# A change to a kernel

A Trainium2 kernel in raw Bass. Each change is traced through the code before it is run; then its result is given, and at the end why.

## The inputs

From the reference program:

~~~python
kernel_name = 'mk_flamingo_gated_d1_seqx_r8_33a254'
~~~

The reference program's inputs, by name, type and shape:

~~~text
x: float32 [16, 128, 256]
ctx_2048: float32 [16, 128, 256]
g_xattn: float32 [1]
g_ffn: float32 [1]
L0_xattn_ssm_kernel: float32 [16, 256]
L0_xattn_D: float32 [16]
L0_ffn_Wg: float32 [256, 8]
L0_ffn_W1: float32 [8, 256, 352]
L0_ffn_W3: float32 [8, 256, 352]
L0_ffn_W2: float32 [8, 352, 256]
L0_ffn_sw1: float32 [256, 352]
L0_ffn_sw3: float32 [256, 352]
L0_ffn_sw2: float32 [352, 256]
~~~

## The kernel

This version passes the check below. Parts that the changes do not touch are left out, as marked.

~~~python
from contextlib import ExitStack
import concourse.bass as bass
from concourse import mybir
F32 = mybir.dt.float32
F32R = mybir.dt.float32r
I32 = mybir.dt.int32
ALU = mybir.AluOpType
ACT = mybir.ActivationFunctionType
AX_X = mybir.AxisListType.X
P = 128
B, CH, L = 16, 128, 256
DH = 8
H = CH // DH
BLK = L // P
NG = 4
GB = B // NG
PL = BLK * GB
NPL = 36
KVH = NPL * PL
QPL = 12
CW = QPL * PL
E, HID, CAP = 8, 352, B * CH // 8
KPAD = L + P - 1
HC = (0, 128, HID - 128)
AGAIN = 2 * 128 - HC[2]
GUW, DW = 2 * 2 * HID, 3 * L
ROW = L + 2
EPS = 1e-5
UNITS = H // 2
CONV = NG * UNITS
XRING, BRING = 3, 3
F0_SLOT = 17
OUT_OF_RANGE = 4096.0
SHARED_USES = 31
SLOTS = F0_SLOT + SHARED_USES
SPLIT_SLOTS = {0: 12, 1: 18}
WIDE_USES = CONV + 2 - F0_SLOT
SGS = 3
LAG = 2
PRODS = 3
POOL_UNITS = (1, 3, 5)
def by_pool(s):
    return s % UNITS in POOL_UNITS
def pool_slots(s):
    return sum(by_pool(k) for k in range(s + 1))
def wait_products(eng, s, by_dve, by_gpsimd):
    if by_pool(s):
        eng.wait_ge(by_gpsimd, pool_slots(s))
    else:
        eng.wait_ge(by_dve, s + 1 - pool_slots(s))
STEPS = {
    "ln1_stats": 0, "ln1_scale": 1, "ln1_apply": 2, "turn_q": 4,
    "residual": 2, "ln2_stats": 3, "ln2_scale": 4, "ln2_apply": 5, "turn_xT": 6, "logits": 7,
    "exp": 7, "places": 9, "gate": 9, "scatter": 10,
}
PREPARING = ("ln1_stats", "ln1_scale", "ln1_apply", "turn_q")
def due(step, s):
    g, late = divmod(s - STEPS[step], UNITS)
    g += 1 if step in PREPARING else -1
    low = 1 if step in PREPARING else 0
    return g if late == 0 and low <= g < NG else -1
def kv_due(s):
    g, u = divmod(s, UNITS)
    return (g + 1, u // 2) if u % 2 == 0 and g + 1 < NG else (-1, 0)
def transposing_uses():
    uses = [("q", 0, 0), ("q", 0, 1)]
    for s in range(SLOTS):
        for what, step, parts in (("r", "residual", 2), ("q", "turn_q", 2), ("xT", "turn_xT", 2),
                                  ("logits", "logits", 1), ("pos", "places", 1)):
            if due(step, s) >= 0:
                uses += [(what, due(step, s), k) for k in range(parts)]
    uses += [("xe", e, 0) for e in range(E)]
    return uses
TP = transposing_uses()
TP_AT = {use: n for n, use in enumerate(TP)}
BY_ACT = {"q": True, "xT": False, "xe": False, "r": False, "logits": False, "pos": False}
def feed_forward_uses():
    uses = []
    for n in range(16):
        uses += [("gu", n, 0), ("gu", n, 1)]
        if n > 0:
            uses += [("y", n - 1, 0)]
        uses += [("gu", n, 2)]
    return uses + [("y", 15, 0)]
FU = feed_forward_uses()
FU_AT = {use: n for n, use in enumerate(FU)}
GU_SEQ = [use for use in FU if use[0] == "gu"]
GU_NUM = {use: n for n, use in enumerate(GU_SEQ)}
def rounding_due(n):
    if n == len(FU) - 1:
        return len(GU_SEQ) - 1
    return GU_NUM[FU[n]] - 1 if FU[n][0] == "gu" else -1
def weight_set(blk):
    return max(0, blk - 7)
def build(nc, x, ctxt, kpad, skip_d, g_x, g_f, wg, w1, w3, w2, sw1, sw3, sw2, out):
    xd = nc.dram_tensor("xd_scratch", (E * CAP, ROW), F32, kind="Internal").ap()
    base = nc.dram_tensor("base_scratch", (B * CH, L), F32, kind="Internal").ap()
    out_rows = out.rearrange("b c l -> (b c) l")
    with ExitStack() as ctx:
        def sb(name, shape, dt=F32):
            return ctx.enter_context(nc.sbuf_tensor(name, shape, dt))
        def sem(name):
            return ctx.enter_context(nc.semaphore(name))
        x_sb = sb("x_sb", [P, B, L])
        ct = sb("ct", [P, 2, H * CW])
        toep = sb("toep", [P, H, L])
        kv = sb("kv", [P, 2, H * KVH])
        qr = sb("qr", [P, 2, H * QPL * PL])
        prod = sb("prod", [P, PRODS, 2 * 512])
        r_sb = sb("r_sb", [P, 2, H * 64])
        zs = sb("zs", [P, 2, 2 * KVH])
        xn = sb("xn", [P, GB, L])
        xrow = sb("xrow", [P, 2, GB, ROW])
        xTh = sb("xTh", [P, 2, 2, GB * P], F32R)
# ... lines 115 to 117 left out
        wgl = sb("wgl", [P, 2, E], F32R)
        w_gu = sb("w_gu", [P, GUW])
        w_d = sb("w_d", [P, DW])
        wh_gu = sb("wh_gu", [P, 2, GUW], F32R)
        wl_gu = sb("wl_gu", [P, 2, GUW], F32R)
        wh_d = sb("wh_d", [P, 2, DW], F32R)
        wl_d = sb("wl_d", [P, 2, DW], F32R)
        sg = sb("sg", [P, SGS, 256])
        hTh = sb("hTh", [P, 2, 3, 256], F32R)
        hTl = sb("hTl", [P, 2, 3, 256], F32R)
# ... lines 128 to 134 left out
        ident = sb("ident", [P, P])
# ... lines 136 to 155 left out
        slotf = sb("slotf", [P, GB])
        dest = sb("dest", [P, B], I32)
        zeros = xrow[:, 1, :, :].rearrange("p b n -> p (b n)")
        after, o = kv[:, 0, :], 0
        xe = after[:, o:o + XRING * 2 * ROW].rearrange("p (i t n) -> p i t n", i=XRING, t=2)
        o += XRING * 2 * ROW
        bg = after[:, o:o + BRING * 2 * L].rearrange("p (i t n) -> p i t n", i=BRING, t=2)
        o += BRING * 2 * L
        fin = after[:, o:o + 4 * L].rearrange("p (i t n) -> p i t n", i=2, t=2)
        w_gu2, w_d2 = kv[:, 1, 0:GUW], kv[:, 1, GUW:GUW + DW]
        tok = sb("tok", [P, E, 2], I32)
        tv = sb("tv", [P, 2])
        z = [ctx.enter_context(nc.psum_tensor(f"z{i}", [P, 2, 512], F32)) for i in range(2)]
        fb = [ctx.enter_context(nc.psum_tensor(f"fb{i}", [P, 512], F32)) for i in range(2)]
        tp = [ctx.enter_context(nc.psum_tensor(f"tp{i}", [P, 512], F32)) for i in range(2)]
# ... lines 171 to 178 left out
        w_high = sem("w_high")
# ... lines 180 to 192 left out
        xrow_done = sem("xrow_done")
        q_done = sem("q_done")
        z_ready = sem("z_ready")
        prods = sem("prods")
        zs_done = sem("zs_done")
        prods_pool = sem("prods_pool")
        reduced = sem("reduced")
        tp_ready = sem("tp_ready")
        tp_free_act = sem("tp_free_act")
        tp_free_dve = sem("tp_free_dve")
# ... lines 203 to 221 left out
        stored = [sem(f"stored{i}") for i in range(2)]
        def view(t, off, dims, parts=P):
            a = t[:]
            row = a.ap[0][0]
            return bass.AP(a.tensor, a.offset + off, [[row, parts], *dims])
        def tp_wait(eng, n):
            if n >= 2:
                by_act = BY_ACT[TP[n - 2][0]]
                count = sum(BY_ACT[TP[k][0]] == by_act for k in range(n - 1))
                eng.wait_ge(tp_free_act if by_act else tp_free_dve, count)
        def f_bank(n):
            if n < WIDE_USES:
                return fb[n % 2][:, :], n - 2
            m = n - WIDE_USES + WIDE_USES % 2
            k = m % 6
            bank = fb[k][:, :] if k < 2 else z[(k - 2) // 2][:, k % 2, :]
            if m < 2:
                return bank, n - 2
            return bank, (n - 6 if m >= 6 else None)
        def plain(ap):
            return ap.bitcast(F32)
        def as_loaded(w):
            if w >= 2 and w % 2 == 0:
                return w_gu2, w_d2, weights_in[1], 64 * (w // 2)
            return w_gu[:, :], w_d[:, :], weights_in[0], 64 * ((w + 1) // 2 + 1)
        def turned(n):
            return sum(use[0] in ("xT", "xe") for use in TP[:n + 1])
        def wait_high(eng, w, part):
            eng.wait_ge(w_high, 2 * w + part + 1)
        def weights_split(eng, w):
            eng.wait_ge(w_low_dve, 2 * w + 2)
            eng.wait_ge(w_low_pool, w + 1)
        norms = [("ln1", 0)]
        for s in range(SLOTS):
            norms += [(what, due(what + "_stats", s)) for what in ("ln1", "ln2") if due(what + "_stats", s) >= 0]
        NORM_AT = {what: n for n, what in enumerate(norms)}
        def norm_read(eng, n):
            what, g = norms[n]
            eng.wait_ge(xn_done if what == "ln1" else xrow_done, g + 1)
        def load_rows(sp, e):
            if e == 0:
                for i in range(2):
                    sp.wait_ge(scattered[i], 16 * B // 2)
            if e >= XRING:
                sp.wait_ge(tp_ready, TP_AT[("xe", e - XRING, 0)] + 1)
                sp.wait_ge(tok_done, e - XRING + 1)
                sp.wait_ge(f_free, FU_AT[("y", 8 + e - XRING, 0)] + 1)
            sp.dma_start(xe[:, e % XRING, :, :],
                         xd[e * CAP:(e + 1) * CAP, :].rearrange("(t p) n -> p t n", p=P)).then_inc(xe_in[e % XRING], 16)
        def kv_planes(g, c, o, a, dims_kv, dims_ct):
            return (view(kv, (g % 2) * H * KVH + 4 * c * KVH + o, [[KVH, 4], *dims_kv]),
                    view(ct, (g % 2) * H * CW + 4 * c * CW + a, [[CW, 4], *dims_ct]))
        def kv_products(eng, g, c, first, done):
            n = 4 - first
            dst, left = kv_planes(g, c, 64 * first, 0, [[64, n], [1, 64]], [[0, n], [1, 64]])
            _, right = kv_planes(g, c, 0, PL * first, [], [[PL, n], [1, 64]])
            eng.tensor_tensor(dst, left, right, ALU.mult)
            dst, left = kv_planes(g, c, 256, 0, [[1, 32]], [[1, 32]])
            _, right = kv_planes(g, c, 0, 32, [], [[1, 32]])
            eng.tensor_tensor(dst, left, right, ALU.mult).then_inc(done, 1)
        def kv_place_free(eng, g):
            eng.wait_ge(ctx_in[g], 16)
            if g >= 2:
                eng.wait_ge(z_ready, UNITS * (g - 1))
        def multiply(eng, s, src, zc, stride):
            g, u = divmod(s, UNITS)
            q0 = (g % 2) * H * CW + 2 * u * CW
            p0 = (s % PRODS) * 1024
            def mul(o, zo, qo, od, zd, qd):
                return eng.tensor_tensor(view(prod, p0 + o, [[512, 2], *od]), view(src, zc + zo, [[stride, 2], *zd]),
                                         view(qr, q0 + qo, [[CW, 2], *qd]), ALU.mult)
            mul(0, 0, 0, [[64, 4], [1, 64]], [[64, 4], [1, 64]], [[PL, 4], [1, 64]])
            mul(256, 256, 32, [[32, 2], [1, 32]], [[0, 2], [1, 32]], [[32, 2], [1, 32]])
            mul(320 + 8, 64, 0, [[72, 2], [1, 64]], [[64, 2], [1, 64]], [[0, 2], [1, 64]])
            mul(448 + 24, 192, 0, [[1, 40]], [[1, 40]], [[1, 40]])
            return mul(320, 192 + 40, 40, [[72, 3], [1, 8]], [[8, 3], [1, 8]], [[8, 3], [1, 8]])
        block = ctx.enter_context(nc.Block())
        @block.sync
        def _(sp):
            def load_ctx(g):
                if g >= 2:
                    sp.wait_ge(kv_pool, 4 * (g - 2) + 3)
                    sp.wait_ge(kv_square, 4 * (g - 2) + 3)
                    if g == 2:
                        sp.wait_ge(kv_dve, 1)
                sp.dma_start(ct[:, g % 2, :], ctxt[g]).then_inc(ctx_in[g], 16)
            def load_x(g):
                sp.dma_start(x_sb[:, GB * g:GB * (g + 1), :],
                             x[GB * g:GB * (g + 1)].rearrange("b c l -> c b l")).then_inc(x_in[g], 16)
            def load_toeplitz(k):
                src = bass.AP(kpad.tensor, kpad.offset + 4 * k * KPAD, [[1, P], [KPAD, 4], [1, L]])
                sp.dma_start(toep[:, 4 * k:4 * k + 4, :], src).then_inc(toep_in[k], 16)
            def load_weights(w):
                if w == 2:
                    sp.wait_ge(z_ready, CONV)
                elif w >= 1:
                    weights_split(sp, max(0, w - 2))
                a1, a3, a2 = (sw1, sw3, sw2) if w == 0 else (w1[w - 1], w3[w - 1], w2[w - 1])
                gu, down, done, _ = as_loaded(w)
                for m, a in ((0, a1), (1, a3)):
                    sp.dma_start(gu[:, m * 2 * HID:(m + 1) * 2 * HID].rearrange("p (k n) -> p k n", k=2),
                                 a.rearrange("(k p) n -> p k n", p=P)).then_inc(done, 16)
                sp.dma_start(down[:, 0:2 * L].rearrange("p (k n) -> p k n", k=2),
                             a2[0:256, :].rearrange("(k p) n -> p k n", p=P)).then_inc(done, 16)
                sp.dma_start(down[AGAIN:P, 2 * L:3 * L], a2[256:HID, :]).then_inc(done, 16)
# ... lines 327 to 366 left out
        def _(pool):
            linked = [0]
            def chain(ins):
                linked[0] += 1
                ins.then_inc(plink, 1)
                pool.wait_ge(plink, linked[0])
            def scale_and_bias(n):
                pool.wait_ge(stats_done, n + 1)
                if n >= 1:
                    norm_read(pool, n - 1)
                chain(pool.tensor_tensor(rstd[:, :], veps[:, :], mhalf[:, :], ALU.pow))
                pool.tensor_tensor(nbias[:, :], mneg[:, :], rstd[:, :], ALU.mult).then_inc(rstd_done, 1)
# ... lines 379 to 382 left out
            pool.affine_select(out=anti[:, :], in_=anti[:, :], compare_op=ALU.not_equal, fill=1.0, base=1 - P,
                               pattern=[[1, P]], channel_multiplier=1).then_inc(pool_consts, 1)
            pool.wait_ge(dve_consts, 5)
            kv_place_free(pool, 0)
            kv_products(pool, 0, 1, 1, kv_pool)
            scale_and_bias(0)
            for c in range(2, 4):
# ... lines 390 to 392 left out
            pool.iota(ebase[:, :, :], pattern=[[0, GB], [CAP, E]], base=0, channel_multiplier=0,
                      allow_small_or_imprecise_dtypes=True).then_inc(pool_consts, 1)
            pool.iota(prio[:, :, :], pattern=[[0, GB], [-1, E]], base=E, channel_multiplier=0,
                      allow_small_or_imprecise_dtypes=True).then_inc(pool_consts, 1)
            def split_up(w):
                wait_high(pool, w, 0)
                up = slice(2 * HID, 4 * HID)
                pool.tensor_tensor(wl_gu[:, w % 2, up], as_loaded(w)[0][:, up], plain(wh_gu[:, w % 2, up]),
                                   ALU.subtract).then_inc(w_low_pool, 1)
            for s in range(SLOTS):
                for what in ("ln1", "ln2"):
                    if due(what + "_scale", s) >= 0:
                        scale_and_bias(NORM_AT[(what, due(what + "_scale", s))])
                if s < CONV and by_pool(s):
                    k = pool_slots(s)
                    pool.wait_ge(zs_done, k)
                    pool.wait_ge(q_done, s // UNITS + 1)
                    if s >= PRODS:
                        pool.wait_ge(reduced, s - PRODS + 1)
                    multiply(pool, s, zs, ((k - 1) % 2) * 2 * KVH, KVH).then_inc(prods_pool, 1)
                g, c = kv_due(s)
                if g >= 0:
                    kv_place_free(pool, g)
                    kv_products(pool, g, c, 1, kv_pool)
                if s == CONV:
                    pool.wait_ge(z_ready, CONV)
                    pool.memset(bg[:, :, :, :], 0.0).then_inc(pool_consts, 1)
                    pool.memset(w_d2[0:AGAIN, 2 * L:3 * L], 0.0).then_inc(pool_consts, 1)
                g = due("scatter", s)
                if g >= 0:
                    if g == 0:
# ... lines 424 to 426 left out
                    pool.iota(xrow[:, g % 2, :, L + 1:L + 2], pattern=[[P, GB], [1, 1]], base=1 + g * GB * P,
                              channel_multiplier=1, allow_small_or_imprecise_dtypes=True).then_inc(numbered, 1)
                    pool.wait_ge(numbered, g + 1)
                    pool.wait_ge(dest_done, g + 1)
# ... lines 431 to 439 left out
            def gather(e):
# ... lines 441 to 446 left out
                for t in range(2):
                    pool.indirect_dma_start(
                        out=bg[:, e % BRING, t, :], out_offset=None, in_=base,
                        in_offset=bass.IndirectOffsetOnAxis(ap=tok[:, e, t:t + 1], axis=0),
                        bounds_check=B * CH - 1, oob_is_err=False).then_inc(gathered[e % BRING], 16)
            split_up(2)
            gather(0)
# ... lines 454 to 465 left out
        def _(act):
            def normalise(n, dst, free):
                what, g = norms[n]
                act.wait_ge(rstd_done, n + 1)
                free()
                for b in range(GB):
                    last = act.activation(dst(b), x_sb[:, GB * g + b, :], ACT.Identity,
                                          bias=nbias[:, b:b + 1], scale=rstd[:, b:b + 1])
                last.then_inc(xn_done if what == "ln1" else xrow_done, 1)
            def norm1(g):
                def free():
                    if g >= 1:
                        act.wait_ge(tp_ready, TP_AT[("q", g - 1, 1)] + 1)
                normalise(NORM_AT[("ln1", g)], lambda b: xn[:, b, :], free)
            def norm2(g):
                def free():
                    if g == 1:
                        act.wait_ge(xd_zeroed, 16 * 4)
                    if g >= 2:
                        act.wait_ge(scattered[g % 2], 16 * GB)
                normalise(NORM_AT[("ln2", g)], lambda b: xrow[:, g % 2, b, 0:L], free)
            def squares(g, c):
                kv_place_free(act, g)
                dst, src = kv_planes(g, c, 0, 0, [[1, 64]], [[1, 64]])
                act.activation(dst, src, ACT.Square).then_inc(kv_square, 1)
            def z_copy(s):
                k = pool_slots(s)
                act.wait_ge(z_ready, s + 1)
                if k > 2:
                    act.wait_ge(prods_pool, k - 2)
                act.activation(view(zs, ((k - 1) % 2) * 2 * KVH, [[KVH, 2], [1, KVH]]),
                               z[s % 2][:, :, 0:KVH], ACT.Copy).then_inc(zs_done, 1)
            def q_copy(g):
                o = (g % 2) * H * QPL * PL
                if g >= 2:
                    act.wait_ge(prods_pool, pool_slots(UNITS * (g - 1) - 1))
                    act.wait_ge(prods, UNITS * (g - 1) - pool_slots(UNITS * (g - 1) - 1))
                for k in range(BLK):
                    n = TP_AT[("q", g, k)]
                    act.wait_ge(tp_ready, n + 1)
                    act.activation(view(qr, o + GB * k, [[QPL * PL, H], [PL, DH], [1, GB]]),
                                   view(tp[n % 2], 0, [[DH, H], [1, DH], [P, GB]]),
                                   ACT.Copy).then_inc(tp_free_act, 1)
                act.wait_ge(tp_free_act, sum(BY_ACT[k[0]] for k in TP[:TP_AT[("q", g, 1)] + 1]))
                act.activation(view(qr, o + DH * PL, [[QPL * PL, H], [1, 4 * PL]]),
                               view(qr, o, [[QPL * PL, H], [1, 4 * PL]]), ACT.Copy).then_inc(q_done, 1)
            def xT_high(g):
                if g >= 2:
                    act.wait_ge(f_ready, FU_AT[("gu", 2 * (g - 2) + 1, 2)] + 1)
                for k in range(2):
                    n = TP_AT[("xT", g, k)]
                    act.wait_ge(tp_ready, n + 1)
                    act.activation(xTh[:, g % 2, k, :], tp[n % 2][:, :], ACT.Copy).then_inc(x_high, 1)
            def exponentials(g):
                act.wait_ge(shifted, g + 1)
                if g >= 1:
                    act.wait_ge(gate_done, g)
                act.activation(ex[:, :, :], sh[:, :, :], ACT.Exp).then_inc(exp_done, 1)
            def silu(n):
                kind, blk, c = FU[n]
                if kind != "gu":
                    return
                k = GU_NUM[FU[n]]
                act.wait_ge(f_ready, n + 1)
                if k >= SGS:
                    act.wait_ge(h_low, k - SGS + 1)
                bank, _ = f_bank(n)
                act.activation(sg[:, k % SGS, :], bank[:, 0:256], ACT.Silu).then_inc(silu_done, 1)
            def hidden_high(n):
                k = rounding_due(n)
                if k < 0:
                    return
                _, blk, c = GU_SEQ[k]
                act.wait_ge(f_free, FU_AT[GU_SEQ[k]] + 1)
                if blk >= 2:
                    act.wait_ge(f_ready, FU_AT[("y", blk - 2, 0)] + 1)
                act.activation(hTh[:, blk % 2, c, :], sg[:, k % SGS, :], ACT.Copy).then_inc(h_high, 1)
            def xe_high(e):
                n = TP_AT[("xe", e, 0)]
                act.wait_ge(tp_ready, n + 1)
                act.wait_ge(f_ready, FU_AT[("gu", (5, 7)[e] if e < 2 else 8 + e - 2, 2)] + 1)
                act.activation(xTh[:, e % 2, :, 0:CAP], tp[n % 2][:, :].rearrange("p (k n) -> p k n", k=2),
                               ACT.Copy).then_inc(x_high, 1)
            def weights_high(w, part):
                i = w % 2
                gu, down, done, count = as_loaded(w)
                if part == 0:
                    act.wait_ge(done, count)
                elif w == 2:
                    act.wait_ge(pool_consts, 7)
                if w >= 2:
                    before = w + 7 - 2
                    act.wait_ge(f_ready, FU_AT[("gu", before, 2) if part == 0 else ("y", before, 0)] + 1)
                src, dst = ((gu, wh_gu), (down, wh_d))[part]
                act.activation(dst[:, i, :], src, ACT.Copy).then_inc(w_high, 1)
            act.wait_ge(small_in, 16 * 4)
            act.activation(tg[:, :], gates[:, :], ACT.Tanh).then_inc(tanh_done, 1)
            act.activation(wgh[:, :, :], wg_sb[:, :, :], ACT.Copy).then_inc(wg_high, 1)
            norm1(0)
            for c in range(1, 4):
                squares(0, c)
            q_copy(0)
            for s in range(SLOTS):
                if s < CONV and by_pool(s):
                    z_copy(s)
                if s >= F0_SLOT:
                    silu(s - F0_SLOT)
                    hidden_high(s - F0_SLOT)
# ... lines 574 to 602 left out
        def _(dve):
            linked = [0]
            def chain(ins):
                linked[0] += 1
                ins.then_inc(link, 1)
                dve.wait_ge(link, linked[0])
            def norm_stats(n):
# ... lines 610 to 618 left out
                dve.tensor_scalar(veps[:, :], mv[:, :, 1], EPS, None, ALU.add)
                dve.tensor_scalar(mneg[:, :], mv[:, :, 0], -1.0, None, ALU.mult).then_inc(stats_done, 1)
            def products(s):
                dve.wait_ge(z_ready, s + 1)
                dve.wait_ge(q_done, s // UNITS + 1)
                if s >= PRODS:
                    dve.wait_ge(reduced, s - PRODS + 1)
                multiply(dve, s, z[s % 2], 0, 512).then_inc(prods, 1)
            def add_terms(s):
                g, u = divmod(s, UNITS)
                wait_products(dve, s, prods, prods_pool)
                if g >= 2 and u == 0:
                    dve.wait_ge(tp_ready, TP_AT[("r", g - 2, 1)] + 1)
                o = (g % 2) * H * 64 + 2 * u * 64
                dve.tensor_reduce(view(r_sb, o, [[64, 2], [1, 64]]),
                                  view(prod, (s % PRODS) * 1024, [[512, 2], [1, 64], [64, 8]]),
                                  AX_X, ALU.add).then_inc(reduced, 1)
            def first_residual(g):
                for k in range(2):
                    n = TP_AT[("r", g, k)]
                    dve.wait_ge(tp_ready, n + 1)
                    if g == 0 and k == 0:
                        dve.wait_ge(tanh_done, 1)
                    xb = x_sb[:, GB * g + 2 * k:GB * g + 2 * k + 2, :].rearrange("p b l -> p (b l)")
                    ins = dve.scalar_tensor_tensor(out=xb, in0=tp[n % 2][:, :], scalar=tg[:, 0:1], in1=xb,
                                                   op0=ALU.mult, op1=ALU.add)
                    ins.then_inc(tp_free_dve, 1)
                dve.wait_ge(tp_free_dve, sum(not BY_ACT[k[0]] for k in TP[:n + 1]))
            def bcast(t):
                return view(t, 0, [[1, GB], [0, E]])
            def choose(g):
                n = TP_AT[("logits", g, 0)]
                lg = view(tp[n % 2], 0, [[E, GB], [1, E]])
                dve.wait_ge(tp_ready, n + 1)
                if g == 0:
                    dve.wait_ge(pool_consts, 5)
# ... lines 655 to 658 left out
                dve.wait_ge(shifted, g + 1)
                dve.tensor_scalar(eq[:, :, :], sh[:, :, :], 0.0, None, ALU.is_equal).then_inc(tp_free_dve, 1)
                dve.wait_ge(tp_free_dve, sum(not BY_ACT[k[0]] for k in TP[:n + 1]))
                chain(dve.tensor_tensor(t1[:, :, :], eq[:, :, :], prio[:, :, :], ALU.mult))
                chain(dve.tensor_reduce(ms[:, :], t1[:, :, :], AX_X, ALU.max))
# ... lines 664 to 681 left out
            def slot_of_token(g):
                n = TP_AT[("pos", g, 0)]
                pos = view(tp[n % 2], 0, [[E, GB], [1, E]])
                dve.wait_ge(tp_ready, n + 1)
                chain(dve.tensor_scalar(t1[:, :, :], pos, float(CAP), OUT_OF_RANGE, ALU.is_ge, ALU.mult))
                ins = dve.tensor_tensor(t2[:, :, :], pos, t1[:, :, :], ALU.add)
                ins.then_inc(tp_free_dve, 1)
                dve.wait_ge(tp_free_dve, sum(not BY_ACT[k[0]] for k in TP[:n + 1]))
                chain(dve.tensor_tensor(t3[:, :, :], t2[:, :, :], ebase[:, :, :], ALU.add))
                chain(dve.tensor_tensor(t2[:, :, :], t3[:, :, :], oh[:, GB * g:GB * (g + 1), :], ALU.mult))
                chain(dve.tensor_reduce(slotf[:, :], t2[:, :, :], AX_X, ALU.add))
                dve.tensor_copy(dest[:, GB * g:GB * (g + 1)], slotf[:, :]).then_inc(dest_done, 1)
            def feed_forward(n):
                kind, blk, c = FU[n]
                bank, _ = f_bank(n)
                if kind == "gu":
                    k = GU_NUM[FU[n]]
                    dve.wait_ge(silu_done, k + 1)
                    dve.tensor_tensor(sg[:, k % SGS, :], bank[:, 256:512], sg[:, k % SGS, :],
                                      ALU.mult).then_inc(f_free, 1)
                elif blk < 8:
                    dve.wait_ge(f_ready, n + 1)
                    xb = x_sb[:, 2 * blk:2 * blk + 2, :].rearrange("p b l -> p (b l)")
                    dve.scalar_tensor_tensor(out=xb, in0=bank, scalar=tg[:, 1:2], in1=xb,
                                             op0=ALU.mult, op1=ALU.add).then_inc(f_free, 1)
                else:
                    e = blk - 8
                    dve.wait_ge(f_ready, n + 1)
                    dve.wait_ge(gathered[e % BRING], 32 * (e // BRING + 1))
                    if e >= 2:
                        dve.wait_ge(stored[e % 2], 32 * (e // 2))
                    for t in range(2):
                        ins = dve.scalar_tensor_tensor(
                            out=fin[:, e % 2, t, :], in0=bank[:, t * L:(t + 1) * L],
                            scalar=xe[:, e % XRING, t, L:L + 1], in1=bg[:, e % BRING, t, :],
                            op0=ALU.mult, op1=ALU.add)
                    ins.then_inc(f_free, 1)
            def turned_low(what, g, k, place):
                n = TP_AT[(what, g, k)]
                dve.wait_ge(x_high, turned(n))
                if what == "xT":
                    src, high, low = tp[n % 2][:, :], xTh[:, place, k, :], xTl[:, place, k, :]
                else:
                    src = tp[n % 2][:, :].rearrange("p (k n) -> p k n", k=2)
                    high, low = xTh[:, place, :, 0:CAP], xTl[:, place, :, 0:CAP]
                dve.tensor_tensor(low, src, plain(high), ALU.subtract).then_inc(tp_free_dve, 1)
            def hidden_low(n):
                k = rounding_due(n)
                if k < 0:
                    return
                _, blk, c = GU_SEQ[k]
                dve.wait_ge(h_high, k + 1)
                if blk >= 2:
                    dve.wait_ge(f_ready, FU_AT[("y", blk - 2, 0)] + 1)
                dve.tensor_tensor(hTl[:, blk % 2, c, :], sg[:, k % SGS, :], plain(hTh[:, blk % 2, c, :]),
                                  ALU.subtract).then_inc(h_low, 1)
            def weights_low(w, part):
                wait_high(dve, w, part)
                i = w % 2
                gu, down, _, _ = as_loaded(w)
                raw, high, low, cols = ((gu, wh_gu, wl_gu, slice(0, 2 * HID)), (down, wh_d, wl_d, slice(0, DW)))[part]
                dve.tensor_tensor(low[:, i, cols], raw[:, cols], plain(high[:, i, cols]),
                                  ALU.subtract).then_inc(w_low_dve, 1)
            def tokens_of_slots(e):
                dve.wait_ge(xe_in[e % XRING], 16 * (e // XRING + 1))
                v = xe[:, e % XRING, :, L + 1]
                chain(dve.tensor_scalar(tv[:, :], v, 0.0, OUT_OF_RANGE, ALU.is_equal, ALU.mult))
                ins = dve.scalar_tensor_tensor(out=tok[:, e, :], in0=tv[:, :], scalar=-1.0, in1=v,
                                               op0=ALU.add, op1=ALU.add)
                ins.then_inc(tok_done, 1)
                dve.wait_ge(tok_done, e + 1)
# ... lines 753 to 758 left out
            def add_skip(k):
                dve.wait_ge(toep_in[k], 16)
                for h in range(4 * k, 4 * k + 4):
                    dve.scalar_tensor_tensor(out=toep[:, h, 0:P], in0=anti[:, :], scalar=d_bc[:, h:h + 1],
                                             in1=toep[:, h, 0:P], op0=ALU.mult, op1=ALU.add).then_inc(diag_added, 1)
            dve.wait_ge(ctx_first, 16)
            kv_products(dve, 0, 0, 0, kv_dve)
# ... lines 766 to 771 left out
            dve.wait_ge(wg_high, 1)
            dve.tensor_tensor(wgl[:, :, :], wg_sb[:, :, :], plain(wgh[:, :, :]), ALU.subtract).then_inc(wg_low, 1)
            for s in range(SLOTS):
                if s < CONV and not by_pool(s):
                    products(s)
                if LAG <= s < CONV + LAG:
                    add_terms(s - LAG)
                if s >= F0_SLOT:
                    feed_forward(s - F0_SLOT)
                    hidden_low(s - F0_SLOT)
# ... lines 782 to 819 left out
        def _(pe):
            def convolve(s):
# ... lines 822 to 828 left out
                if g == 0:
                    pe.wait_ge(diag_added, 2 * u + 2)
                if s >= 2:
                    wait_products(pe, s - 2, prods, zs_done)
                for k in range(2):
                    h = 2 * u + k
                    o = (g % 2) * H * KVH + h * KVH
                    pe.matmul(view(z[s % 2], k * 512 + GB, [[PL, NPL], [1, GB]]), toep[:, h, P:2 * P],
                              view(kv, o, [[PL, NPL], [1, GB]]), start=True, stop=False,
                              skip_group_check=True)
                    mm = pe.matmul(z[s % 2][:, k, 0:KVH], toep[:, h, 0:P], view(kv, o, [[1, KVH]]),
                                   start=False, stop=True, skip_group_check=True)
                mm.then_inc(z_ready, 1)
            def turn_q(g):
                pe.wait_ge(xn_done, g + 1)
                for k in range(BLK):
                    n = TP_AT[("q", g, k)]
                    tp_wait(pe, n)
                    for b in range(GB):
                        mm = pe.transpose(tp[n % 2][:, b * P:(b + 1) * P], xn[:, b, k * P:(k + 1) * P], ident[:, :])
                    mm.then_inc(tp_ready, 1)
            def turn_r(g):
                pe.wait_ge(reduced, UNITS * (g + 1))
                for k in range(2):
                    n = TP_AT[("r", g, k)]
                    tp_wait(pe, n)
                    for j in range(2 * BLK):
                        b, blk = 2 * k + j // BLK, j % BLK
                        src = view(r_sb, (g % 2) * H * 64 + blk * GB + b, [[PL, CH]])
                        mm = pe.transpose(tp[n % 2][:, j * P:(j + 1) * P], src, ident[:, :])
                    mm.then_inc(tp_ready, 1)
            def turn_xT(g):
                pe.wait_ge(xrow_done, g + 1)
                for k in range(2):
                    n = TP_AT[("xT", g, k)]
                    tp_wait(pe, n)
                    for b in range(GB):
                        mm = pe.transpose(tp[n % 2][:, b * P:(b + 1) * P],
                                          xrow[:, g % 2, b, k * P:(k + 1) * P], ident[:, :])
                    mm.then_inc(tp_ready, 1)
            def wait_xT(g):
                pe.wait_ge(tp_free_dve, sum(not BY_ACT[k[0]] for k in TP[:TP_AT[("xT", g, 1)] + 1]))
            def logits(g):
                n = TP_AT[("logits", g, 0)]
                tp_wait(pe, n)
                wait_xT(g)
                if g == 0:
                    pe.wait_ge(wg_low, 1)
                for b in range(GB):
                    for k in range(2):
                        for j, (xt, wt) in enumerate(((xTh, wgh), (xTh, wgl), (xTl, wgh))):
                            mm = pe.matmul(tp[n % 2][:, b * E:(b + 1) * E], xt[:, g % 2, k, b * P:(b + 1) * P],
                                           wt[:, k, :], start=(k == 0 and j == 0), stop=(k == 1 and j == 2))
                mm.then_inc(tp_ready, 1)
            def places(g):
                n = TP_AT[("pos", g, 0)]
# ... lines 885 to 891 left out
                pe.matmul(o, ones[:, :], acc[:, GB * g:GB * (g + 1), :].rearrange("p b e -> p (b e)"),
                          start=False, stop=True).then_inc(tp_ready, 1)
            def feed_forward(n):
                kind, blk, c = FU[n]
                bank, before = f_bank(n)
                if before is None:
                    for s in (CONV - 2, CONV - 1):
                        wait_products(pe, s, prods, zs_done)
                elif before >= 0:
                    pe.wait_ge(f_free, before + 1)
                w = weight_set(blk)
                i = w % 2
                if kind == "gu":
                    if c == 0:
                        if blk < 8:
                            wait_xT(blk // 2)
                        else:
                            pe.wait_ge(tp_free_dve, sum(not BY_ACT[k[0]] for k in TP[:TP_AT[("xe", blk - 8, 0)] + 1]))
                        pe.wait_ge(w_low_dve, 2 * w + 1)
                        pe.wait_ge(w_low_pool, w + 1)
                    place = (blk // 2) % 2 if blk < 8 else blk % 2
                    first = (blk % 2) * 256 if blk < 8 else 0
                    for m in range(2):
                        for k in range(2):
                            col = (m * 2 + k) * HID + HC[c]
                            for j, (wt, xt) in enumerate(((wh_gu, xTh), (wl_gu, xTh), (wh_gu, xTl))):
                                mm = pe.matmul(bank[:, m * 256:(m + 1) * 256], wt[:, i, col:col + P],
                                               xt[:, place, k, first:first + 256],
                                               start=(k == 0 and j == 0), stop=(k == 1 and j == 2))
                    mm.then_inc(f_ready, 1)
                else:
                    pe.wait_ge(h_high, GU_NUM[("gu", blk, 2)] + 1)
                    pe.wait_ge(h_low, GU_NUM[("gu", blk, 2)] + 1)
                    pe.wait_ge(w_low_dve, 2 * w + 2)
                    for t in range(2):
                        for c in range(3):
                            for j, (ht, wt) in enumerate(((hTh, wh_d), (hTl, wh_d), (hTh, wl_d))):
                                mm = pe.matmul(bank[:, t * L:(t + 1) * L], ht[:, blk % 2, c, t * P:(t + 1) * P],
                                               wt[:, i, c * L:(c + 1) * L],
                                               start=(c == 0 and j == 0), stop=(c == 2 and j == 2))
                    mm.then_inc(f_ready, 1)
            def turn_xe(e):
                n = TP_AT[("xe", e, 0)]
                tp_wait(pe, n)
                pe.wait_ge(xe_in[e % XRING], 16 * (e // XRING + 1))
                for k in range(2):
                    for t in range(2):
                        mm = pe.transpose(tp[n % 2][:, k * CAP + t * P:k * CAP + (t + 1) * P],
                                          xe[:, e % XRING, t, k * P:(k + 1) * P], ident[:, :])
                mm.then_inc(tp_ready, 1)
            pe.wait_ge(pool_consts, 1)
            convolve(0)
# ... lines 944 to 973 left out
def kernel(**inputs):
# ... lines 975 to 978 left out
    args = [nc.dram_tensor(name, v.shape, F32, kind="ExternalInput").ap() for name, v in arrays.items()]
    out = nc.dram_tensor("out", (B, CH, L), F32, kind="ExternalOutput").ap()
# ... lines 981 to 984 left out
~~~

## The check

Each version is built for the chip and then run in the instruction-level simulator with its race detector on. The run must end, and the outputs must be finite and agree with the reference within bounds. A version can fail by a data race, a semaphore race, a deadlock, NaN or inf, wrong values, a read of memory that it has not written, or a refusal by the build. The simulator fills memory that was never written with NaN and refuses most reads of bytes that still belong to an earlier tile.

## Change 1, to the kernel above

~~~diff
--- before.py
+++ after.py
@@ -33,21 +33,14 @@
 OUT_OF_RANGE = 4096.0
 SHARED_USES = 31
 SLOTS = F0_SLOT + SHARED_USES
-SPLIT_SLOTS = {0: 12, 1: 18}
+SPLIT_SLOTS = {0: 12, 1: CONV + 4}
 WIDE_USES = CONV + 2 - F0_SLOT
 SGS = 3
-LAG = 2
-PRODS = 3
-POOL_UNITS = (1, 3, 5)
-def by_pool(s):
-    return s % UNITS in POOL_UNITS
-def pool_slots(s):
-    return sum(by_pool(k) for k in range(s + 1))
-def wait_products(eng, s, by_dve, by_gpsimd):
-    if by_pool(s):
-        eng.wait_ge(by_gpsimd, pool_slots(s))
-    else:
-        eng.wait_ge(by_dve, s + 1 - pool_slots(s))
+LAG = 1
+PRODS = 2
+KVQ = 4 * KVH
+KVRING = 5
+TERMS = 4
 STEPS = {
     "ln1_stats": 0, "ln1_scale": 1, "ln1_apply": 2, "turn_q": 4,
     "residual": 2, "ln2_stats": 3, "ln2_scale": 4, "ln2_apply": 5, "turn_xT": 6, "logits": 7,
@@ -104,11 +97,8 @@
         x_sb = sb("x_sb", [P, B, L])
         ct = sb("ct", [P, 2, H * CW])
         toep = sb("toep", [P, H, L])
-        kv = sb("kv", [P, 2, H * KVH])
-        qr = sb("qr", [P, 2, H * QPL * PL])
-        prod = sb("prod", [P, PRODS, 2 * 512])
-        r_sb = sb("r_sb", [P, 2, H * 64])
-        zs = sb("zs", [P, 2, 2 * KVH])
+        kv = sb("kv", [P, KVRING * KVQ])
+        half = sb("half", [P, 2, H * TERMS * 64])
         xn = sb("xn", [P, GB, L])
         xrow = sb("xrow", [P, 2, GB, ROW])
         xTh = sb("xTh", [P, 2, 2, GB * P], F32R)
@@ -118,10 +108,15 @@
         wgl = sb("wgl", [P, 2, E], F32R)
         w_gu = sb("w_gu", [P, GUW])
         w_d = sb("w_d", [P, DW])
-        wh_gu = sb("wh_gu", [P, 2, GUW], F32R)
-        wl_gu = sb("wl_gu", [P, 2, GUW], F32R)
-        wh_d = sb("wh_d", [P, 2, DW], F32R)
-        wl_d = sb("wl_d", [P, 2, DW], F32R)
+        with ExitStack() as early:
+            qr = early.enter_context(nc.sbuf_tensor("qr", [P, 2, H * QPL * PL], F32))
+            prod = early.enter_context(nc.sbuf_tensor("prod", [P, PRODS, 2 * 512], F32))
+        wh_gu, wl_gu, wh_d, wl_d = ([None, None] for _ in range(4))
+        for i in (1, 0):
+            wh_gu[i], wl_gu[i] = sb(f"wh_gu{i}", [P, GUW], F32R), sb(f"wl_gu{i}", [P, GUW], F32R)
+            wh_d[i], wl_d[i] = sb(f"wh_d{i}", [P, DW], F32R), sb(f"wl_d{i}", [P, DW], F32R)
+            if i == 1:
+                spare = sb("spare", [P, 768])
         sg = sb("sg", [P, SGS, 256])
         hTh = sb("hTh", [P, 2, 3, 256], F32R)
         hTl = sb("hTl", [P, 2, 3, 256], F32R)
@@ -156,13 +151,14 @@
         slotf = sb("slotf", [P, GB])
         dest = sb("dest", [P, B], I32)
         zeros = xrow[:, 1, :, :].rearrange("p b n -> p (b n)")
-        after, o = kv[:, 0, :], 0
+        after, o = kv, 0
         xe = after[:, o:o + XRING * 2 * ROW].rearrange("p (i t n) -> p i t n", i=XRING, t=2)
         o += XRING * 2 * ROW
         bg = after[:, o:o + BRING * 2 * L].rearrange("p (i t n) -> p i t n", i=BRING, t=2)
         o += BRING * 2 * L
         fin = after[:, o:o + 4 * L].rearrange("p (i t n) -> p i t n", i=2, t=2)
-        w_gu2, w_d2 = kv[:, 1, 0:GUW], kv[:, 1, GUW:GUW + DW]
+        after = half[:, :, :].rearrange("p i n -> p (i n)")
+        w_gu2, w_d2 = after[:, 0:GUW], after[:, GUW:GUW + DW]
         tok = sb("tok", [P, E, 2], I32)
         tv = sb("tv", [P, 2])
         z = [ctx.enter_context(nc.psum_tensor(f"z{i}", [P, 2, 512], F32)) for i in range(2)]
@@ -194,9 +190,7 @@
         q_done = sem("q_done")
         z_ready = sem("z_ready")
         prods = sem("prods")
-        zs_done = sem("zs_done")
-        prods_pool = sem("prods_pool")
-        reduced = sem("reduced")
+        halved = sem("halved")
         tp_ready = sem("tp_ready")
         tp_free_act = sem("tp_free_act")
         tp_free_dve = sem("tp_free_dve")
@@ -269,7 +263,7 @@
             sp.dma_start(xe[:, e % XRING, :, :],
                          xd[e * CAP:(e + 1) * CAP, :].rearrange("(t p) n -> p t n", p=P)).then_inc(xe_in[e % XRING], 16)
         def kv_planes(g, c, o, a, dims_kv, dims_ct):
-            return (view(kv, (g % 2) * H * KVH + 4 * c * KVH + o, [[KVH, 4], *dims_kv]),
+            return (view(kv, (4 * g + c) % KVRING * KVQ + o, [[KVH, 4], *dims_kv]),
                     view(ct, (g % 2) * H * CW + 4 * c * CW + a, [[CW, 4], *dims_ct]))
         def kv_products(eng, g, c, first, done):
             n = 4 - first
@@ -279,10 +273,10 @@
             dst, left = kv_planes(g, c, 256, 0, [[1, 32]], [[1, 32]])
             _, right = kv_planes(g, c, 0, 32, [], [[1, 32]])
             eng.tensor_tensor(dst, left, right, ALU.mult).then_inc(done, 1)
-        def kv_place_free(eng, g):
+        def kv_place_free(eng, g, c):
             eng.wait_ge(ctx_in[g], 16)
-            if g >= 2:
-                eng.wait_ge(z_ready, UNITS * (g - 1))
+            if 4 * g + c >= KVRING:
+                eng.wait_ge(z_ready, 2 * (4 * g + c - KVRING) + 2)
         def multiply(eng, s, src, zc, stride):
             g, u = divmod(s, UNITS)
             q0 = (g % 2) * H * CW + 2 * u * CW
@@ -313,7 +307,7 @@
                 sp.dma_start(toep[:, 4 * k:4 * k + 4, :], src).then_inc(toep_in[k], 16)
             def load_weights(w):
                 if w == 2:
-                    sp.wait_ge(z_ready, CONV)
+                    sp.wait_ge(tp_ready, TP_AT[("r", NG - 1, 1)] + 1)
                 elif w >= 1:
                     weights_split(sp, max(0, w - 2))
                 a1, a3, a2 = (sw1, sw3, sw2) if w == 0 else (w1[w - 1], w3[w - 1], w2[w - 1])
@@ -383,7 +377,7 @@
             pool.affine_select(out=anti[:, :], in_=anti[:, :], compare_op=ALU.not_equal, fill=1.0, base=1 - P,
                                pattern=[[1, P]], channel_multiplier=1).then_inc(pool_consts, 1)
             pool.wait_ge(dve_consts, 5)
-            kv_place_free(pool, 0)
+            kv_place_free(pool, 0, 1)
             kv_products(pool, 0, 1, 1, kv_pool)
             scale_and_bias(0)
             for c in range(2, 4):
@@ -394,29 +388,34 @@
                       allow_small_or_imprecise_dtypes=True).then_inc(pool_consts, 1)
             pool.iota(prio[:, :, :], pattern=[[0, GB], [-1, E]], base=E, channel_multiplier=0,
                       allow_small_or_imprecise_dtypes=True).then_inc(pool_consts, 1)
+            def add_halves(s):
+                g, u = divmod(s, UNITS)
+                pool.wait_ge(prods, s + 1)
+                if g >= 2 and u == 0:
+                    pool.wait_ge(tp_ready, TP_AT[("r", g - 2, 1)] + 1)
+                o = (s % PRODS) * 1024
+                first, second = (view(prod, o + i * 256, [[512, 2], [1, 256]]) for i in range(2))
+                pool.tensor_tensor(view(half, (g % 2) * H * 256 + 2 * u * 256, [[256, 2], [1, 256]]), first, second,
+                                   ALU.add).then_inc(halved, 1)
             def split_up(w):
                 wait_high(pool, w, 0)
                 up = slice(2 * HID, 4 * HID)
-                pool.tensor_tensor(wl_gu[:, w % 2, up], as_loaded(w)[0][:, up], plain(wh_gu[:, w % 2, up]),
+                pool.tensor_tensor(wl_gu[w % 2][:, up], as_loaded(w)[0][:, up], plain(wh_gu[w % 2][:, up]),
                                    ALU.subtract).then_inc(w_low_pool, 1)
             for s in range(SLOTS):
                 for what in ("ln1", "ln2"):
                     if due(what + "_scale", s) >= 0:
                         scale_and_bias(NORM_AT[(what, due(what + "_scale", s))])
-                if s < CONV and by_pool(s):
-                    k = pool_slots(s)
-                    pool.wait_ge(zs_done, k)
-                    pool.wait_ge(q_done, s // UNITS + 1)
-                    if s >= PRODS:
-                        pool.wait_ge(reduced, s - PRODS + 1)
-                    multiply(pool, s, zs, ((k - 1) % 2) * 2 * KVH, KVH).then_inc(prods_pool, 1)
+                if LAG <= s < CONV + LAG:
+                    add_halves(s - LAG)
                 g, c = kv_due(s)
                 if g >= 0:
-                    kv_place_free(pool, g)
+                    kv_place_free(pool, g, c)
                     kv_products(pool, g, c, 1, kv_pool)
-                if s == CONV:
+                if s == CONV + 3:
                     pool.wait_ge(z_ready, CONV)
                     pool.memset(bg[:, :, :, :], 0.0).then_inc(pool_consts, 1)
+                    pool.wait_ge(tp_ready, TP_AT[("r", NG - 1, 1)] + 1)
                     pool.memset(w_d2[0:AGAIN, 2 * L:3 * L], 0.0).then_inc(pool_consts, 1)
                 g = due("scatter", s)
                 if g >= 0:
@@ -485,21 +484,13 @@
                         act.wait_ge(scattered[g % 2], 16 * GB)
                 normalise(NORM_AT[("ln2", g)], lambda b: xrow[:, g % 2, b, 0:L], free)
             def squares(g, c):
-                kv_place_free(act, g)
+                kv_place_free(act, g, c)
                 dst, src = kv_planes(g, c, 0, 0, [[1, 64]], [[1, 64]])
                 act.activation(dst, src, ACT.Square).then_inc(kv_square, 1)
-            def z_copy(s):
-                k = pool_slots(s)
-                act.wait_ge(z_ready, s + 1)
-                if k > 2:
-                    act.wait_ge(prods_pool, k - 2)
-                act.activation(view(zs, ((k - 1) % 2) * 2 * KVH, [[KVH, 2], [1, KVH]]),
-                               z[s % 2][:, :, 0:KVH], ACT.Copy).then_inc(zs_done, 1)
             def q_copy(g):
                 o = (g % 2) * H * QPL * PL
                 if g >= 2:
-                    act.wait_ge(prods_pool, pool_slots(UNITS * (g - 1) - 1))
-                    act.wait_ge(prods, UNITS * (g - 1) - pool_slots(UNITS * (g - 1) - 1))
+                    act.wait_ge(prods, UNITS * (g - 1))
                 for k in range(BLK):
                     n = TP_AT[("q", g, k)]
                     act.wait_ge(tp_ready, n + 1)
@@ -551,13 +542,15 @@
                 gu, down, done, count = as_loaded(w)
                 if part == 0:
                     act.wait_ge(done, count)
+                    if w == 1:
+                        act.wait_ge(halved, CONV)
                 elif w == 2:
                     act.wait_ge(pool_consts, 7)
                 if w >= 2:
                     before = w + 7 - 2
                     act.wait_ge(f_ready, FU_AT[("gu", before, 2) if part == 0 else ("y", before, 0)] + 1)
                 src, dst = ((gu, wh_gu), (down, wh_d))[part]
-                act.activation(dst[:, i, :], src, ACT.Copy).then_inc(w_high, 1)
+                act.activation(dst[i][:, :], src, ACT.Copy).then_inc(w_high, 1)
             act.wait_ge(small_in, 16 * 4)
             act.activation(tg[:, :], gates[:, :], ACT.Tanh).then_inc(tanh_done, 1)
             act.activation(wgh[:, :, :], wg_sb[:, :, :], ACT.Copy).then_inc(wg_high, 1)
@@ -566,8 +559,6 @@
                 squares(0, c)
             q_copy(0)
             for s in range(SLOTS):
-                if s < CONV and by_pool(s):
-                    z_copy(s)
                 if s >= F0_SLOT:
                     silu(s - F0_SLOT)
                     hidden_high(s - F0_SLOT)
@@ -622,17 +613,8 @@
                 dve.wait_ge(z_ready, s + 1)
                 dve.wait_ge(q_done, s // UNITS + 1)
                 if s >= PRODS:
-                    dve.wait_ge(reduced, s - PRODS + 1)
+                    dve.wait_ge(halved, s - PRODS + 1)
                 multiply(dve, s, z[s % 2], 0, 512).then_inc(prods, 1)
-            def add_terms(s):
-                g, u = divmod(s, UNITS)
-                wait_products(dve, s, prods, prods_pool)
-                if g >= 2 and u == 0:
-                    dve.wait_ge(tp_ready, TP_AT[("r", g - 2, 1)] + 1)
-                o = (g % 2) * H * 64 + 2 * u * 64
-                dve.tensor_reduce(view(r_sb, o, [[64, 2], [1, 64]]),
-                                  view(prod, (s % PRODS) * 1024, [[512, 2], [1, 64], [64, 8]]),
-                                  AX_X, ALU.add).then_inc(reduced, 1)
             def first_residual(g):
                 for k in range(2):
                     n = TP_AT[("r", g, k)]
@@ -740,7 +722,7 @@
                 i = w % 2
                 gu, down, _, _ = as_loaded(w)
                 raw, high, low, cols = ((gu, wh_gu, wl_gu, slice(0, 2 * HID)), (down, wh_d, wl_d, slice(0, DW)))[part]
-                dve.tensor_tensor(low[:, i, cols], raw[:, cols], plain(high[:, i, cols]),
+                dve.tensor_tensor(low[i][:, cols], raw[:, cols], plain(high[i][:, cols]),
                                   ALU.subtract).then_inc(w_low_dve, 1)
             def tokens_of_slots(e):
                 dve.wait_ge(xe_in[e % XRING], 16 * (e // XRING + 1))
@@ -772,10 +754,8 @@
             dve.wait_ge(wg_high, 1)
             dve.tensor_tensor(wgl[:, :, :], wg_sb[:, :, :], plain(wgh[:, :, :]), ALU.subtract).then_inc(wg_low, 1)
             for s in range(SLOTS):
-                if s < CONV and not by_pool(s):
+                if s < CONV:
                     products(s)
-                if LAG <= s < CONV + LAG:
-                    add_terms(s - LAG)
                 if s >= F0_SLOT:
                     feed_forward(s - F0_SLOT)
                     hidden_low(s - F0_SLOT)
@@ -829,10 +809,10 @@
                 if g == 0:
                     pe.wait_ge(diag_added, 2 * u + 2)
                 if s >= 2:
-                    wait_products(pe, s - 2, prods, zs_done)
+                    pe.wait_ge(prods, s - 1)
                 for k in range(2):
                     h = 2 * u + k
-                    o = (g % 2) * H * KVH + h * KVH
+                    o = (4 * g + c) % KVRING * KVQ + h % 4 * KVH
                     pe.matmul(view(z[s % 2], k * 512 + GB, [[PL, NPL], [1, GB]]), toep[:, h, P:2 * P],
                               view(kv, o, [[PL, NPL], [1, GB]]), start=True, stop=False,
                               skip_group_check=True)
@@ -848,14 +828,16 @@
                         mm = pe.transpose(tp[n % 2][:, b * P:(b + 1) * P], xn[:, b, k * P:(k + 1) * P], ident[:, :])
                     mm.then_inc(tp_ready, 1)
             def turn_r(g):
-                pe.wait_ge(reduced, UNITS * (g + 1))
+                pe.wait_ge(halved, UNITS * (g + 1))
                 for k in range(2):
                     n = TP_AT[("r", g, k)]
                     tp_wait(pe, n)
                     for j in range(2 * BLK):
                         b, blk = 2 * k + j // BLK, j % BLK
-                        src = view(r_sb, (g % 2) * H * 64 + blk * GB + b, [[PL, CH]])
-                        mm = pe.transpose(tp[n % 2][:, j * P:(j + 1) * P], src, ident[:, :])
+                        for t in range(TERMS):
+                            src = view(half, (g % 2) * H * 256 + t * 64 + blk * GB + b, [[256, H], [PL, DH]])
+                            mm = pe.matmul(tp[n % 2][:, j * P:(j + 1) * P], src, ident[:, :], is_transpose=True,
+                                           start=(t == 0), stop=(t == TERMS - 1))
                     mm.then_inc(tp_ready, 1)
             def turn_xT(g):
                 pe.wait_ge(xrow_done, g + 1)
@@ -895,8 +877,7 @@
                 kind, blk, c = FU[n]
                 bank, before = f_bank(n)
                 if before is None:
-                    for s in (CONV - 2, CONV - 1):
-                        wait_products(pe, s, prods, zs_done)
+                    pe.wait_ge(prods, CONV)
                 elif before >= 0:
                     pe.wait_ge(f_free, before + 1)
                 w = weight_set(blk)
@@ -915,7 +896,7 @@
                         for k in range(2):
                             col = (m * 2 + k) * HID + HC[c]
                             for j, (wt, xt) in enumerate(((wh_gu, xTh), (wl_gu, xTh), (wh_gu, xTl))):
-                                mm = pe.matmul(bank[:, m * 256:(m + 1) * 256], wt[:, i, col:col + P],
+                                mm = pe.matmul(bank[:, m * 256:(m + 1) * 256], wt[i][:, col:col + P],
                                                xt[:, place, k, first:first + 256],
                                                start=(k == 0 and j == 0), stop=(k == 1 and j == 2))
                     mm.then_inc(f_ready, 1)
@@ -927,7 +908,7 @@
                         for c in range(3):
                             for j, (ht, wt) in enumerate(((hTh, wh_d), (hTl, wh_d), (hTh, wl_d))):
                                 mm = pe.matmul(bank[:, t * L:(t + 1) * L], ht[:, blk % 2, c, t * P:(t + 1) * P],
-                                               wt[:, i, c * L:(c + 1) * L],
+                                               wt[i][:, c * L:(c + 1) * L],
                                                start=(c == 0 and j == 0), stop=(c == 2 and j == 2))
                     mm.then_inc(f_ready, 1)
             def turn_xe(e):
~~~

### Trace

1. Diff in order.
- Constants: SPLIT_SLOTS[1] moves from 18 to CONV+4, LAG becomes 1, PRODS 2; KVQ, KVRING and TERMS are new; the unit-sharing helpers go.
- Buffers: `kv` becomes a five-place ring; `half` replaces `r_sb`; `zs` goes. `qr` and `prod` live in `early`, closed before the weight buffers of set 1 are allocated.
- Late buffers: `xe`, `bg`, `fin` lie in `kv`; `w_gu2`, `w_d2` lie in `half`.
- Semaphores: `halved` replaces `reduced`, `zs_done`, `prods_pool`.
- `kv_place_free` takes the quarter; `load_weights(2)` waits for the last residual transpose.
- GpSimd: `add_halves` replaces its multiplications; the memsets move to slot CONV+3.
- ScalarE: `z_copy` goes; `weights_high(1, 0)` waits on `halved`.
- VectorE: all products, no `add_terms`.
- TensorE: ring offsets, simpler waits, and `turn_r` sums four transposes.

2. Numbers: H=16, UNITS=8, CONV=32, PL=8, KVH=288, KVQ=1152, SLOTS=48. In fp32 elements per partition, the removed allocations are kv 9216, qr 3072, prod 3072, r_sb 2048, zs 1152 and weights 8704, in all 27264. The new ones are kv 5760, half 8192, the shared area 5120 and set 0 at 4352, in all 23424. Space falls.

3. Does the overlay have the intended extent? qr is 2·16·96=3072 and prod is 2·1024=2048, together 5120. Set 1 takes 1408+1408+768+768=4352, and `spare` adds 768, again 5120. Set 0 therefore starts beyond `prod`, so `weights_high(0)` at slot 12 does not touch live products. This holds with the stack-like release that `early` implies.

4. Who writes set 1 first? `weights_high(1, 0)`, at slot 36, after `act.wait_ge(halved, CONV)`. The 32nd `halved` comes from `add_halves(31)`, which waited for `prods` 32. Thus the last qr read (VectorE) and the last prod read (GpSimd) are complete. ScalarE's own qr writes precede `q_done`, on which the products wait. `weights_low` and `split_up` wait for `w_high`, so they inherit the order. The first user of set 1 is block 8: its first use is FU index 3+4·7=31, after the shared loop of uses 0..30. Moving the split to slot 36 is early enough.

5. Are the product ring and `halved` consistent? products(0) and products(1) need no release. products(2) waits for `halved` 1, that is add_halves(0), the reader of place 0. products(17) waits for 16, that is add_halves(15), place 1. products(31) waits for 30, add_halves(29), place 1. Each semaphore has one incrementing engine.

6. Could VectorE and GpSimd block each other? products(s) needs add_halves(s-2), issued in Pool slot s-1, ahead of that slot's kv work and scatter. Pool slot s asks for `prods` s at its addition, from VectorE slot s-1. A scale in the same slot uses statistics due one slot earlier. A scatter in slot 18 can stall for `dest_done`, but products(18) needs only Pool slot 17. `slot_of_token`'s callers are partly left out; no printed cycle follows.

7. Does `multiply` still fill what `add_halves` reads? Per head its writes cover 0..255, 256..319, 328..391 with 400..463, 472..511, and 320..327, 392..399, 464..471. That is all 512. The addition pairs 0..255 with 256..511, leaving four terms of 64. GpSimd touches only SBUF here; VectorE reads one PSUM tensor and one SBUF tensor, which the Trainium skill's PSUM page allows.

8. `half` reuse: group 2 at s=16 waits for `TP_AT[("r", 0, 1)]`, produced in PE slot 10; group 3 at s=24 waits for r(1,1), from slot 18. Both readers are done before overwriting. Within `half`, head h sits at 256h, matching 2u·256 plus [[256,2]].

9. `turn_r`: the source offset is t·64+blk·4+b with dims [[256,16],[8,8]], giving 128 columns in channel order h·8+d, as the old [[8,128]] did over 64-wide heads. Output is 128 columns of a 512-column bank, start at t=0, stop at t=3. Does the start of column block j+1 destroy block j? It clears the bank's bits, not data, and block j is already complete. Does a transpose add at all? The Trainium skill's PSUM page says 1- and 2-byte transposes never accumulate, and that an fp32 transpose did set the bit on its outputs. These operands are fp32, so without `start` t=1..3 should add. The exclusion is confined to narrow types, but the page does not state an accumulating fp32 transpose outright; this is residual risk.

10. The kv ring: quarter q=4g+c sits at q%5. Quarter 5 replaces quarter 0 and waits for `z_ready` 2, covering units 0 and 1. Quarter 10 replaces quarter 5 and waits for 12, covering units 10 and 11. Quarter 15 waits for 22, covering units 20 and 21. `kv_due(s)` produces quarter s/2+4, hence asks for `z_ready` s; that quarter is used at unit s+8. convolve(s-1) depends on products(s-3), so no loop closes. TensorE reads `(4 * g + c) % KVRING * KVQ + h % 4 * KVH`, agreeing with the writers if `c` is the quarter; its definition falls in left-out lines of `convolve`.

11. z banks: convolve(s) waits for `prods` s-1, which covers unit s-2; ScalarE no longer copies z. Feed-forward takes z banks after `prods` 32, the last VectorE reads. q_copy(2) waits for `prods` 8 before reusing qr place 0, and q_copy(3) for 16.

12. Late aliases: xe 1548, bg 1536 and fin 1024 total 4108 of kv's 5760. The bg memset waits for `z_ready` 32. xe loads wait for all scatters; the last, Pool slot 42, follows that same wait. fin is written after expert matmuls, later still. w_gu2 and w_d2 occupy 2176 of 8192; both DMA and memset wait for r(3,1), and `turn_r(3)` waited for `halved` 32. The earlier reader of this half, `turn_r(2)`, precedes it on TensorE and its completion is counted lower in `tp_ready`.

13. Does Pool slot 35 deadlock on r(3,1)? That is PE slot 34; it needs add_halves(31) from Pool slot 32 and tp releases by earlier VectorE work. That group's ln2 scale is slot 36, its xT slot 38. No reverse dependency is printed. The memset order still yields `pool_consts` 7 before `weights_high(2, 1)`. On SP, later loads may be held longer; the order is in left-out lines, but slot 34 has no printed dependence on the weights so held.

14. Weighing: no printed access is unordered and no count is off by one. The riskiest new access is set 1 written over qr and prod, closed by `act.wait_ge(halved, CONV)`. Next is the fp32 transpose accumulation, which would give wrong values if it overwrote. The forecast is a pass.

Verdict before the run: it passes the check (chance of passing: 80 in 100).

### Result

The version was refused by the build.

~~~text
AssertionError: matmul: the stationary operand (lhsT) lowers to [[8192, 128], [256, 16], [8, 8]], which must be a [K, M] pattern with exactly one free dimension (got 3 dims including the partition dim); slice or rearrange lhsT so its free dims merge (the compiler back end: "RHS AP can only have one free dimension")
  line 962, in kernel: build(nc, *args, out)
  line 799, in build: @block.tensor
  line 934, in _: work(due(step, s))
  line 839, in turn_r: mm = pe.matmul(tp[n % 2][:, j * P:(j + 1) * P], src, ident[:, :], is_transpose=True,
~~~

## Trying a fix

The message rejects the stationary operand of the `pe.matmul` in `turn_r`: beyond the partition dim it keeps two free dims, `[256, 16]` and `[8, 8]`, where one is allowed. `half` has 8192 elements per partition, and `add_halves` stores each head as four adjacent terms of 64. Eight channels at step 8 span 64, but the next head starts 256 on, so the dims cannot merge. The removed `r_sb` had heads 64 apart, giving `[[PL, CH]]`. The new `src` line, resting on the `[[256, 2], [1, 256]]` store, set it off. A repair can place one term's heads 64 apart. Making the term the outer dim, 1024 per term, does this in the existing addition without a copy; splitting the matmul per head would scatter the output partitions. No other printed stationary operand has two free dims.

~~~diff
--- before.py
+++ after.py
@@ -395,7 +395,7 @@
                     pool.wait_ge(tp_ready, TP_AT[("r", g - 2, 1)] + 1)
                 o = (s % PRODS) * 1024
-                first, second = (view(prod, o + i * 256, [[512, 2], [1, 256]]) for i in range(2))
-                pool.tensor_tensor(view(half, (g % 2) * H * 256 + 2 * u * 256, [[256, 2], [1, 256]]), first, second,
-                                   ALU.add).then_inc(halved, 1)
+                first, second = (view(prod, o + i * 256, [[512, 2], [64, TERMS], [1, 64]]) for i in range(2))
+                pool.tensor_tensor(view(half, (g % 2) * H * 256 + 2 * u * 64, [[64, 2], [H * 64, TERMS], [1, 64]]),
+                                   first, second, ALU.add).then_inc(halved, 1)
             def split_up(w):
                 wait_high(pool, w, 0)
@@ -836,5 +836,5 @@
                         b, blk = 2 * k + j // BLK, j % BLK
                         for t in range(TERMS):
-                            src = view(half, (g % 2) * H * 256 + t * 64 + blk * GB + b, [[256, H], [PL, DH]])
+                            src = view(half, (g % 2) * H * 256 + t * H * 64 + blk * GB + b, [[PL, CH]])
                             mm = pe.matmul(tp[n % 2][:, j * P:(j + 1) * P], src, ident[:, :], is_transpose=True,
                                            start=(t == 0), stop=(t == TERMS - 1))
~~~

The source becomes `[[8, 128]]`, one free dim. Term t fills 1024t to 1024t+1023 of the group's 4096, and unit u writes 128 elements in each, so writers stay disjoint and the total is unchanged. The addition now has three free dims, as `multiply` already uses. Group halves, waits and late aliases keep their extents. The remaining risk is a fault hidden so far: accumulation by fp32 transposes, or an order in left-out lines. A pass is more likely than not. Chance of passing: 77 in 100.

The patched version passed the check.

The run confirms that one mergeable free dimension satisfies the build and, with the new store, that the sums of the four fp32 transposes agree with the reference in the simulator; it was not run on a chip. The patch cures the fault for the check. It adds no wait and gives up no part of the change. The two hunks were tested only together.

## Why change 1 failed

The deciding rule comes from the message: outside the DoubleRow modes, a stationary operand may have only one free dimension once its free dims have merged. Before the change, `r_sb` kept 64 elements per head, so `[[PL, CH]]` walked all channels of a row in one dimension.

On a chip. The build refuses this version, so no program exists and nothing reaches a chip.

The trace in hindsight. Step 9 went wrong. It checked only the order of the 128 channels against the old `[[8,128]]` and never asked whether a stationary operand may have two free dimensions. The printed code showed the difference, since the old source was a single dimension. No printed stationary operand in the old kernel needs two unmergeable free dimensions, though the limit itself is stated only by the message.

Step 9's residual risk, that the fp32 transposes might not add, did not come about in the simulator: the patched version keeps `is_transpose=True` with the same `start` and `stop`, and it passes. Step 8's "head h sits at 256h" was correct, and was the layout that made the operand illegal.

To carry over. When a change alters the layout of a buffer that TensorE reads as its stationary operand, or the pattern it reads there, lower the access pattern by hand and check that its free dimensions merge into one: outer step equal to inner step times inner count.
